# A change to a kernel

A Trainium2 kernel in raw Bass. Each change is traced through the code before it is run; then its result is given, and at the end why.

## The inputs

From the reference program:

~~~python
kernel_name = 'mk_cond_resid_d4_seqx_r8_7f0c8b'
~~~

The reference program's inputs, by name, type and shape:

~~~text
x: float32 [32, 32, 256]
itok_B_0_7: int32 [32]
itok_Bx257_0_4111: int32 [32, 257]
itok_B_37_3939: int32 [32]
itok_B_1_198: int32 [32]
itok_B_0_6: int32 [32]
L0_cond_weights: float32 [8, 32, 32]
L1_cond_Wq: float32 [256, 256]
L1_cond_Wk: float32 [128, 256]
L1_cond_Wv: float32 [128, 256]
L1_cond_Wo: float32 [256, 256]
L1_cond_q_norm_scale: float32 [32]
L1_cond_k_norm_scale: float32 [32]
L1_cond_k_blocks: float32 [4112, 4, 16, 32]
L1_cond_v_blocks: float32 [4112, 4, 16, 32]
L2_cond_weights: float32 [200, 32, 32]
L3_cond_W: float32 [256, 256]
L3_cond_A: float32 [8, 16, 256]
L3_cond_Bm: float32 [8, 256, 16]
L3_cond_scalings: float32 [8]
~~~

## The kernel

This version passes the check below. Parts that the changes do not touch are left out, as marked.

~~~python
import concourse.bass as bass
from concourse import mybir
from contextlib import ExitStack
F32 = mybir.dt.float32
I32 = mybir.dt.int32
ALU = mybir.AluOpType
ACT = mybir.ActivationFunctionType
AX_X = mybir.AxisListType.X
P = 128
B, T, D = 32, 32, 256
G, HPG, HD = 4, 2, 32
H = G * HPG
BLOCK, NBLK, NPHYS = 16, 257, 4112
WINDOW = 128
SCALE = 256.0 ** -0.5
EPS = 1e-6
NT = B * T // P
BPT = P // T
HT = NT // 2
NJ = 4
NCH = NJ + 1
# ... lines 22 to 29 stand in the diff
E_ = HD + 1
VAT = G * HD
ROW = VAT + G * E_
WQ = NCH * T
BIG = 1e30
# ... lines 35 to 52 left out
def program(nc, x, ints, consts, fdata, table12, kv, w0, w2, wqkv, wo, w3, ball, out):
    kv_tok = nc.dram_tensor("kv_tok", (B * T + P, ROW), F32, kind="Internal").ap()
    w2_b = nc.dram_tensor("w2_b", (B, T * T), F32, kind="Internal").ap()
# ... lines 56 to 59 left out
    with ctx:
        def sb(name, shape, dt=F32):
            return ctx.enter_context(nc.sbuf_tensor(name, shape, dt))
# ... lines 63 to 66 left out
        fd = sb("fd", [P, 65])
        ones = sb("ones", [P, P])
        xs = sb("xs", [P, NT, D])
        wqkv_sb = sb("wqkv_sb", [P, 2, 512])
# ... lines 71 to 81 stand in the diff
        q = sb("q", [P, NT, D])
# ... lines 83 to 89 stand in the diff
        sq = sb("sq", [P, HT, D])
        yn = sb("yn", [P, HT, D])
        tc_ = sb("tc", [P, HT, D])
        ts_ = sb("ts", [P, HT, D])
        st = sb("st", [P, 4, 5, HT * H])
        cosT = sb("cosT", [P, NT, 16])
        sinT = sb("sinT", [P, NT, 16])
        sc1 = sb("sc1", [P, 4, 16])
        CC = sb("CC", [P, NT, 4, 16])
        SS = sb("SS", [P, NT, 4, 16])
        m3 = sb("m3", [P, B])
# ... lines 101 to 104 left out
        it = sb("it", [P, 1], I32)
        i0 = sb("i0", [P, NT], I32)
# ... lines 107 to 109 left out
        lo = sb("lo", [P, 2, NT])
        keep = sb("keep", [P, 2, NT])
# ... lines 112 to 114 left out
        tw = sb("tw", [P, TWW], I32)
# ... lines 116 to 119 left out
        qe = sb("qe", [P, 9, 4])
        qp = sb("qp", [P, T, 4])
        qi = sb("qi", [P, T])
# ... lines 123 to 133 left out
        lw = sb("lw", [P, NSLOT * BLOCK])
        vp = sb("vp", [P, 704])
        shf = sb("shf", [P, 37])
        vv = sb("vv", [P, NJ * T + 2 + T])
        vs = sb("vs", [P, NJ * T + 2 + T])
# ... lines 139 to 159 stand in the diff
        w0_sem = [sem(f"w0_{i}") for i in range(NT)]
        q_sem = [sem(f"quad_{i}") for i in range(NT)]
        ov_sem = [sem(f"ov_{i}") for i in range(NT)]
        out_sem = [sem(f"out_{i}") for i in range(2)]
        block = ctx.enter_context(nc.Block())
        def C(name):
            a, w = C_AT[name]
            return cst[:, a:a + w]
        def I(name):
            a, w = I_AT[name]
            return ii[:, a:a + w]
        ident = C("ident")
        def over(t, start, *dims):
            return bass.AP(tensor=t.tensor, offset=t.offset + start, ap=[list(t.ap[0])] + [list(d) for d in dims])
        def half_of(n):
            return slice(HT * n, HT * n + HT)
        def rope_operands(n):
            nh, half, a = (G, n, 2) if n < 2 else (H, n - 2, 0)
            tiles = half_of(half)
            at = D // 2 if n == 1 else 0
            def heads(t, at=0):
                return t[:, :, at:at + nh * HD].rearrange("p i (h d) -> p i h d", d=HD)
            def table(t):
                return t[:, tiles, a:a + 2, :].rearrange("p i a d -> p i (a d)").unsqueeze(2)\
                    .broadcast_to([P, HT, nh, HD])
            raw, rot = (heads(kvr[:, tiles, :]), heads(kvn[:, tiles, :])) if n < 2 else (heads(q[:, tiles, :]),) * 2
            inv = st[:, n, 3, 0:nh * HT].rearrange("p (i h) -> p i h", h=nh).unsqueeze(3)\
                .broadcast_to([P, HT, nh, HD])
            if n < 2:
                sqv = heads(sq, at)
            elif n == 2:
# ... lines 191 to 198 stand in the diff
            sp.dma_start(cst[:, :], consts).then_inc(S["consts"], 16)
            for half in range(2):
                sp.dma_start(xs[:, half_of(half), :], x_rows[:, half_of(half), :]).then_inc(x_sem[half], 16)
# ... lines 202 to 210 stand in the diff
                sp.wait_ge(S["ve"], HT * (half + 1))
                sp.dma_start(kv_tok[0:B * T, :].rearrange("(i p) c -> p i c", p=P)[:, half_of(half), :],
                             kvn[:, half_of(half), :]).then_inc(S["kvs"], 16)
# ... lines 214 to 221 stand in the diff
                sp.wait_ge(S["ye"], m + 1)
                sp.dma_start(out_rows[:, m, :], res[:, m % 2, :]).then_inc(out_sem[m % 2], 16)
            for j in range(2):
                sp.wait_ge(out_sem[j], 16 * NT // 2)
        @block.gpsimd
        def _(pool):
# ... lines 228 to 230 left out
            def load_w0(i):
                gather(w0bd[:, i, :], w0, i0[:, i:i + 1], w0_sem[i])
            def load_quads(i):
                gather(kvw[:, i, 0:NJ, :].rearrange("p j c -> p (j c)"), quads, qidx[:, i:i + 1], q_sem[i])
            def overlay(i):
                pool.wait_ge(q_sem[i], 16)
# ... lines 237 to 243 stand in the diff
            for i in range(NT):
                load_w0(i)
            gather(w2r[:, :], w2, I("condb")[0:B], S["w2g"])
# ... lines 247 to 280 stand in the diff
        def _(act):
            act.dma_start(wqkv_sb[:, :, :], wqkv).then_inc(S["wqkv"], 16)
            act.dma_start(fd[:, :], fdata).then_inc(S["fdata"], 16)
            act.wait_ge(S["trig"], 1)
            nc.scalar.activation(sinT[:, :, :], sinT[:, :, :], ACT.Sin).then_inc(S["sin"], 1)
            nc.scalar.activation(cosT[:, :, :], cosT[:, :, :], ACT.Sin, bias=C("halfpi"), scale=-1.0)\
                .then_inc(S["sin"], 1)
            nc.scalar.activation(warm[:, 0:1], C("halfpi"), ACT.Sqrt)
# ... lines 289 to 299 stand in the diff
                act.wait_ge(S["qp"], i + 1)
                acopy(q[:, i, :], ps[4 + i % 2][:, 0:256]).then_inc(S["qe"], 1)
            def squares(n):
                raw, _rot, _y, _tc, _ts, _cc, _ss, _inv, sqv = rope_operands(n)
                act.wait_ge(S["kve" if n < 2 else "qe"], HT * (n % 2 + 1))
                nc.scalar.activation(sqv, raw, ACT.Square).then_inc(S["sqs"], 1)
            def x2a_out(i):
# ... lines 307 to 387 stand in the diff
            def link(ins):
                chain[0] += 1
                ins.then_inc(S["dch"], 1)
                dve.wait_ge(S["dch"], chain[0])
            v = nc.vector
            v.memset(ones[:, :], 1.0).then_inc(S["msd"], 1)
# ... lines 394 to 405 left out
            link(v.tensor_scalar(ia[:, NT + 3:], I("kvr"), 15, None, ALU.bitwise_and))
# ... lines 407 to 461 left out
            v.tensor_tensor(bidx[:, :], b_x, b_m, ALU.add).then_inc(S["bi"], 1)
            v.tensor_copy(qidx[:, :], qit[:, 0:NT]).then_inc(S["qi"], 1)
# ... lines 464 to 479 left out
            v.scalar_tensor_tensor(out=lwt[:, :], in0=red[:, 2, :], scalar=red[:, 1, 0:1], in1=C("orow")[0:NU],
                                   op0=ALU.max, op1=ALU.add).then_inc(S["lw"], 1)
            dve.wait_ge(S["wr"], 2)
            v.tensor_scalar(am[:, :, :].rearrange("p s b -> p (s b)"), twr, wu, red[:, 0, 1:2], ALU.is_equal,
                            ALU.mult).then_inc(S["lw"], 1)
# ... lines 485 to 515 stand in the diff
                        link(v.tensor_tensor(a, a, mean, ALU.mult))
                        link(v.tensor_scalar(a, a, -0.5 * fold, 1.5 * fold, ALU.mult, ALU.add))
# ... lines 518 to 525 stand in the diff
            d1, own_at = oh[:, 4:8], WINDOW - 3
            old = vp[:, 0:NJ * T * 4].rearrange("p (j s k) -> p j s k", j=NJ, s=T)
            v.tensor_tensor(old, over(lw[:, :], 0, (1, NJ), (4, T), (4, 4)), over(oh4, 0, (0, NJ), (0, T), (1, 4)),
                            ALU.mult)
            sh = vp[:, NJ * T * 4:NJ * T * 4 + 37 * 4].rearrange("p (t k) -> p t k", k=4)
# ... lines 531 to 538 stand in the diff
            edge, old2 = vv[:, NJ * T:NJ * T + 2], over(vv[:, :], 0, (T, 2))
            t2 = tiny[:, 4:6]
            link(v.scalar_tensor_tensor(out=t2, in0=edge, scalar=0.5, in1=C("bndc"), op0=ALU.is_lt, op1=ALU.mult))
            link(v.tensor_tensor(t2, t2, edge, ALU.add))
            link(v.tensor_tensor(t2, t2, old2, ALU.subtract))
            link(v.tensor_tensor(t2, t2, fix[:, :], ALU.mult))
            link(v.tensor_tensor(old2, old2, t2, ALU.add))
            link(v.tensor_scalar(vs[:, :], vv[:, :], 0.5, SKIP, ALU.is_lt, ALU.mult))
            link(v.scalar_tensor_tensor(out=vs[:, :], in0=vv[:, :], scalar=-1.0, in1=vs[:, :], op0=ALU.add,
                                        op1=ALU.add))
# ... lines 549 to 612 stand in the diff
                m = n - 2
# ... lines 614 to 637 stand in the diff
            tr = nc.tensor.transpose
            def x_transpose(i):
                if i % HT == 0:
                    pe.wait_ge(x_sem[i // HT], 16)
                if i >= 2:
                    pe.wait_ge(S["x0s"], i - 1)
                for c in range(2):
                    mm(ps[2 * (i % 2) + c][:, 0:P], xs[:, i, c * P:(c + 1) * P], ident, is_transpose=True, start=True,
                       stop=False)
            def mix(i):
                pe.wait_ge(w0_sem[i], 16)
                for c in range(2):
# ... lines 650 to 665 stand in the diff
            mix(0)
            pe.wait_ge(S["wqkv"], 16)
# ... lines 668 to 676 stand in the diff
                           tile_position=(0, 32 * k))
                    mm(ps[6][0:NU, 0:NU], ones[:, 0:NU], dw[:, :, :].rearrange("p k b -> p (k b)"), start=True,
                       stop=True).then_inc(S["wr"], 1)
                    pe.wait_ge(S["dg"], 2)
                    mm(ps[7][0:NU, 0:TWW * B], ones[:, 0:NU], dtw[:, :, :].rearrange("p s b -> p (s b)"),
                       start=True, stop=True).then_inc(S["wr"], 1)
                if i + 2 < NT:
                    x_transpose(i + 2)
                if i == 5:
                    pe.wait_ge(S["lw"], 2)
                    for s in range(NSLOT):
                        for c in range(BPT):
                            at = B * s + NT * c
                            last = mm(ps[7][32 * c:32 * c + 32, BLOCK * s:BLOCK * s + BLOCK],
                                      am[:, :, :].rearrange("p s b -> p (s b)")[:, at:at + 32], lwt[:, :],
# ... lines 692 to 699 stand in the diff
                if i == 0:
                    pe.wait_ge(S["x0s"], NT)
                    pe.wait_ge(S["lw"], 2)
                if i == 1:
                    pe.wait_ge(S["lke"], 1)
                for c in range(2):
                    last = tr(ps[6 + i % 2][:, c * P:(c + 1) * P], x0T[:, i, c, :], ident)
                last.then_inc(S["xkp"], 1)
            def x0_mixed(i):
# ... lines 709 to 713 left out
                for c in range(2):
                    bank, rows = ps[2 * (i % 2) + c][:, 0:P], x0k[:, i, c * P:(c + 1) * P]
                    last = mm(bank, rows, w2bd[:, i, :], start=True, stop=True)
# ... lines 717 to 721 left out
                x0_mixed(i)
            def q_transposes(i, bank):
                for k in range(2):
                    for h in range(HPG):
# ... lines 726 to 843 stand in the diff
    def put(name, a):
        o, w = C_AT[name]
        c[:, o:o + w] = a
    put("ident", np.eye(P))
# ... lines 848 to 855 left out
    half = HD // 2
# ... lines 857 to 870 left out
def kernel(**inputs):
# ... lines 872 to 877 left out
        return np.repeat(v.reshape(NT, BPT).T, T, axis=0)
# ... lines 879 to 884 left out
    ints = np.concatenate([tok(kvl), col(kvl[batch]), row(kvl[BPT * (np.arange(B) % NT) + np.arange(B) // NT]), np.ones((P, NT + 1), np.int32), col(NROW * batch),
# ... lines 886 to 895 left out
    fdata = np.concatenate([np.broadcast_to(a["L1_cond_q_norm_scale"][None, :], (P, HD)),
                            np.broadcast_to(a["L1_cond_k_norm_scale"][None, :], (P, HD)),
                            np.repeat(a["L3_cond_scalings"], 16)[:, None]], axis=1)
    def blocks(w):
        full = np.zeros((w.shape[0], BPT, HD, BPT, HD), np.float32)
        for j in range(BPT):
            full[:, j, :, j, :] = w
        return full.reshape(-1, P)
    def split(w):
# ... lines 905 to 912 stand in the diff
        "table12": windows, "kv": kvc.reshape(NPHYS * BLOCK, ROW),
        "w0": blocks(a["L0_cond_weights"]), "w2": a["L2_cond_weights"].reshape(-1, T * T),
        "wqkv": wqkv, "wo": wo, "w3": w3,
# ... lines 916 to 926 left out
~~~

## The check

Each version is built for the chip and then run in the instruction-level simulator with its race detector on. The run must end, and the outputs must be finite and agree with the reference within bounds. A version can fail by a data race, a semaphore race, a deadlock, NaN or inf, wrong values, a read of memory that it has not written, or a refusal by the build. The simulator fills memory that was never written with NaN and refuses most reads of bytes that still belong to an earlier tile.

## Change 1, to the kernel above

~~~diff
--- before.py
+++ after.py
@@ -22,8 +22,6 @@
 NW = 3
 NSLOT = 11
 TWW = 12
-GP = G // 2
-KQ = 4
 PADF = 8
 NROW = NBLK + PADF + TWW
 NU = NW * B
@@ -71,11 +69,11 @@
         w3_sb = sb("w3_sb", [P, 2, 384])
         ball_sb = sb("ball_sb", [P, D])
         w0bd = sb("w0bd", [P, NT, P])
-        wo_sb = w0bd[:, :, :].rearrange("p i f -> p (i f)").rearrange("p (k f) -> p k f", k=KQ)
+        wo_sb = sb("wo_sb", [P, HPG, D])
         w2r = sb("w2r", [B, T * T])
-        w2d = sb("w2d", [P, B, T])
+        w2d = sb("w2d", [P, NT * 2, T])
         w2bd = sb("w2bd", [P, NT, P])
-        w2q = sb("w2q", [P, B, P])
+        w2dd = sb("w2dd", [P, NT * 2, P])
         x0T = sb("x0T", [P, NT, 2, P])
         x0k = xs
         x2a = sb("x2a", [P, NT, 2, P])
@@ -83,7 +81,7 @@
         kvn = sb("kvn", [P, NT, ROW])
         kvw = sb("kvw", [P, NT, NCH, ROW])
         bnd = sb("bnd", [P, ROW])
-        KT = sb("KT", [P, 2, NCH * P])
+        KT = sb("KT", [P, 2, BPT, WQ])
         qT = sb("qT", [P, NT, HPG, P])
         kvr = qT[:, :, :, :].rearrange("p i h t -> p i (h t)")
         mask = sb("mask", [P, NT, WQ])
@@ -139,21 +137,21 @@
         vt = sb("vt", [P, NCH, T])
         oidx = sb("oidx", [P, NCH, NT], I32)
         sm = sb("sm", [P, H, WQ])
-        pr = sb("pr", [P, GP, NCH, 2 * HPG, T])
+        pr = sb("pr", [P, G, NCH, HPG, T])
         mn = sb("mn", [P, 2, H])
-        PT = sb("PT", [P, 2, GP, NCH, P])
-        rs = sb("rs", [P, BPT, GP])
-        o_sb = sb("o_sb", [P, 2, BPT, GP, HD])
-        om = sb("om", [P, KQ, 2, T])
+        PT = sb("PT", [P, 2, G, NCH, HPG * T])
+        rs = sb("rs", [P, H])
+        o_sb = sb("o_sb", [P, 2, 2, P])
+        om = sb("om", [P, 2, 2, HPG, T])
         x2T = sq[:, 0:2, :].rearrange("p k (c s) -> p k c s", c=2)
         res = sq[:, 2:4, :]
         xaT = dtw[:, 0:8, :].rearrange("p (k c) b -> p k (c b)", k=2)
         pp = ctx.enter_context(nc.psum_tensor("pp", [P, 8, 512], F32))
         ps = [pp[:, i, :] for i in range(8)]
-        KT_BANK, OM_BANK, X_BANK = 4, 5, 6
-        O_AT, OM_AT, Y_AT, XA_AT = WQ * HPG, P, P, P
-        names = ("ints consts fdata wqkv wo w3 ball msd msp i0 it tw dg qi bi bndg kvs w2g w2i w2s w2dl w2bd w2q "
-                 "wr lw lk lke oi mask trig sin x0p x0s kvp kve ve qp qe sqs ss rt cck ccq half rot xkp xke xap x2e "
+        O_BANK, Y_BANK, X_BANK = 4, 6, 7
+        K_AT, OM_AT, XA_AT = WQ * HPG, 256, 256
+        names = ("ints consts fdata wqkv wo w3 ball msd msp i0 it tw dg qi bi bndg kvs w2g w2i w2s w2dl w2bd w2dd "
+                 "wr lw lk lke oi mask trig sin x0p x0s kp kve vp ve qp qe sqs ss rt cc rot xkp xke xap x2e "
                  "qtp qte ktp kte sp smn ex pt ob on omp ome x2p x2d yap yae yp ye dch").split()
         S = {n: sem(n) for n in names}
         x_sem = [sem(f"x_{i}") for i in range(2)]
@@ -191,8 +189,7 @@
                 sqv = over(pr[:, :, :, :, :], 0, (D, HT), (HD, H), (1, HD))
             else:
                 sqv = over(sm[:, :, :], 0, (D, HT), (HD, H), (1, HD))
-            tsv = over(PT[:, :, :, :, :], 0, (D, HT), (HD, H), (1, HD)) if n == 2 else heads(ts_, at)
-            return raw, rot, heads(yn, at), heads(tc_, at), tsv, table(CC), table(SS), inv, sqv
+            return raw, rot, heads(yn, at), heads(tc_, at), heads(ts_, at), table(CC), table(SS), inv, sqv
         @block.sync
         def _(sp):
             sp.dma_start(ii[:, :], ints).then_inc(S["ints"], 16)
@@ -202,9 +199,11 @@
             sp.wait_ge(S["w2i"], 1)
             sp.dma_start(w2_b, w2r[:, :]).then_inc(S["w2s"], 16)
             sp.wait_ge(S["w2s"], 16)
-            for k in range(KQ):
-                sp.dma_start(w2d[32 * k:32 * k + 32, :, :], w2_b.rearrange("b (c d) -> c b d", c=T))\
-                    .then_inc(S["w2dl"], 16)
+            w2_of = w2_b.rearrange("(m h k) (c d) -> h k c m d", h=2, k=2, c=T)
+            for b in range(BPT):
+                for k in range(2):
+                    sp.dma_start(w2d[32 * b:32 * b + 32, :, :].rearrange("p (m k) d -> p k m d", k=2)[:, k, :, :],
+                                 w2_of[b // HPG, k]).then_inc(S["w2dl"], 16)
             sp.wait_ge(S["msd"], 3)
             for half in range(2):
                 sp.wait_ge(S["rot"], half + 1)
@@ -214,8 +213,7 @@
                 if half == 0:
                     sp.wait_ge(S["bndg"], 16)
                     sp.dma_start(kv_tok[B * T:B * T + P, :], bnd[:, :]).then_inc(S["kvs"], 16)
-            sp.wait_ge(S["x0p"], NT)
-            sp.dma_start(wo_sb, wo).then_inc(S["wo"], 16)
+            sp.dma_start(wo_sb[:, :, :], wo).then_inc(S["wo"], 16)
             sp.dma_start(w3_sb[:, :, :], w3).then_inc(S["w3"], 16)
             sp.dma_start(ball_sb[:, :], ball).then_inc(S["ball"], 16)
             for m in range(NT):
@@ -237,7 +235,7 @@
                 for j in range(NCH):
                     gather(kvw[:, i, j, :], kv_tok, oidx[:, j, i:i + 1], ov_sem[i],
                            bounds_check=B * T + P - 1, oob_is_err=False)
-            nc.gpsimd.memset(w2q[:, :, :], 0.0).then_inc(S["msp"], 1)
+            nc.gpsimd.memset(w2dd[:, :, :], 0.0).then_inc(S["msp"], 1)
             pool.wait_ge(S["it"], 1)
             gather(tw[:, :], table12, it[:, 0:1], S["tw"])
             pool.wait_ge(S["i0"], 1)
@@ -247,34 +245,16 @@
             pool.wait_ge(S["bi"], 1)
             gather(bnd[:, :], kv, bidx[:, 0:1], S["bndg"])
             pool.wait_ge(S["qi"], 1)
-            for i in range(2):
-                load_quads(i)
+            load_quads(0)
             pool.wait_ge(S["w2g"], 16)
             nc.gpsimd.tensor_scalar(over(w2r[:, :], 0, (T + 1, T)), over(w2r[:, :], 0, (T + 1, T)), 1.0, None, ALU.add)\
                 .then_inc(S["w2i"], 1)
-            pool.wait_ge(S["cck"], 2)
-            raw, _rot, _y, tc, tsn, cc, ss, _inv, _sq = rope_operands(1)
-            pool.wait_ge(S["kve"], NT)
-            nc.gpsimd.tensor_tensor(tc, raw, cc, ALU.mult).then_inc(S["half"], 1)
-            nc.gpsimd.tensor_tensor(tsn, raw, ss, ALU.mult).then_inc(S["half"], 1)
-            for dst, src in ((CC, cosT), (SS, sinT)):
-                nc.gpsimd.tensor_tensor(dst[:, :, 0:2, :], src[:, :, :].unsqueeze(2).broadcast_to([P, NT, 2, 16]),
-                                        sc1[:, 0:2, :].unsqueeze(1).broadcast_to([P, NT, 2, 16]), ALU.mult)\
-                    .then_inc(S["ccq"], 1)
-            for i in range(2, 4):
-                load_quads(i)
-            raw, _rot, _y, tc, tsn, cc, ss, _inv, _sq = rope_operands(2)
-            pool.wait_ge(S["ccq"], 2)
-            pool.wait_ge(S["qe"], HT)
-            nc.gpsimd.tensor_tensor(tsn, raw, ss, ALU.mult).then_inc(S["half"], 1)
-            for i in range(4, 6):
+            for i in range(1, NT):
                 load_quads(i)
             pool.wait_ge(S["oi"], 1)
             pool.wait_ge(S["kvs"], 48)
             for i in range(NT):
                 overlay(i)
-                if i + 6 < NT:
-                    load_quads(i + 6)
         def acopy(dst, src):
             return nc.scalar.activation(dst, src, ACT.Copy)
         @block.scalar
@@ -289,11 +269,13 @@
             def x0T_out(i):
                 act.wait_ge(S["x0p"], i + 1)
                 acopy(x0T[:, i, :, :], pp[:, 2 * (i % 2):2 * (i % 2) + 2, 0:P]).then_inc(S["x0s"], 1)
-            def kv_out(i):
-                act.wait_ge(S["kvp"], i + 1)
+            def k_out(i):
+                act.wait_ge(S["kp"], i + 1)
+                acopy(kvr[:, i, 0:VAT], ps[4 + i % 2][:, 0:VAT]).then_inc(S["kve"], 1)
+            def v_out(i):
+                act.wait_ge(S["vp"], i + 1)
                 if i == 0:
                     act.wait_ge(S["msd"], 3)
-                acopy(kvr[:, i, 0:VAT], ps[4 + i % 2][:, 0:VAT]).then_inc(S["kve"], 1)
                 acopy(kvn[:, i, VAT:].rearrange("p (g e) -> p g e", e=E_)[:, :, 0:HD],
                       ps[4 + i % 2][:, VAT:256].rearrange("p (g d) -> p g d", d=HD)).then_inc(S["ve"], 1)
             def q_out(i):
@@ -307,81 +289,81 @@
                 act.wait_ge(S["xap"], i + 1)
                 acopy(x2a[:, i, :, :], pp[:, 2 * (i % 2):2 * (i % 2) + 2, 0:P]).then_inc(S["x2e"], 1)
             def root(n):
-                nh = G if n < 2 else H
                 act.wait_ge(S["ss"], n + 1)
-                nc.scalar.activation(st[:, n, 1, 0:nh * HT], st[:, n, 0, 0:nh * HT], ACT.Sqrt).then_inc(S["rt"], 1)
+                if n == 1:
+                    nc.scalar.activation(st[:, 0:2, 1, 0:G * HT], st[:, 0:2, 0, 0:G * HT], ACT.Sqrt)\
+                        .then_inc(S["rt"], 2)
+                else:
+                    nc.scalar.activation(st[:, n, 1, :], st[:, n, 0, :], ACT.Sqrt).then_inc(S["rt"], 1)
             x0T_out(0)
             for i in range(1, NT):
                 x0T_out(i)
-                kv_out(i - 1)
+                k_out(i - 1)
                 if i == HT:
                     squares(0)
-            kv_out(NT - 1)
+            k_out(NT - 1)
             squares(1)
-            root(0)
-            for i in range(HT):
+            for i in range(NT):
+                v_out(i)
+            root(1)
+            for i in range(NT):
                 q_out(i)
-                if i == 2:
-                    root(1)
-            squares(2)
-            for i in range(HT, NT):
-                q_out(i)
+                if i == HT - 1:
+                    squares(2)
             squares(3)
-            act.wait_ge(S["w2dl"], 64)
+            act.wait_ge(S["w2dl"], 128)
             act.wait_ge(S["msd"], 2)
             for b in range(BPT):
                 rows = slice(32 * b, 32 * b + 32)
                 acopy(w2bd[rows, :, rows],
-                      w2d[rows, :, :].rearrange("p (i b) t -> p i b t", b=BPT)[:, :, b, :]).then_inc(S["w2bd"], 1)
+                      w2d[rows, :, :].rearrange("p (i k) t -> p i k t", k=2)[:, :, b % 2, :]).then_inc(S["w2bd"], 1)
             for i in range(NT):
                 act.wait_ge(S["xkp"], i + 1)
                 acopy(x0k[:, i, :], ps[6 + i % 2][:, 0:256]).then_inc(S["xke"], 1)
                 if i >= 1:
                     x2a_out(i - 1)
+                if i == 4:
+                    root(2)
             x2a_out(NT - 1)
-            root(2)
             act.wait_ge(S["msp"], 1)
-            for k in range(KQ):
+            for k in range(BPT):
                 rows = slice(32 * k, 32 * k + 32)
-                acopy(w2q[rows, :, rows], w2d[rows, :, :]).then_inc(S["w2q"], 1)
+                acopy(w2dd[rows, :, rows], w2d[rows, :, :]).then_inc(S["w2dd"], 1)
             for c in range(2):
                 act.wait_ge(S["qtp"], 2 * c + 2)
-                acopy(qT[:, 2 * c:2 * c + 2, :, :].rearrange("p i h t -> p (i h t)"), ps[6 + c][:, 0:512])\
+                acopy(qT[:, 2 * c:2 * c + 2, :, :].rearrange("p i h t -> p (i h t)"), ps[4 + c][:, 0:512])\
                     .then_inc(S["qte"], 2)
-            root(3)
             nc.scalar.activation(warm[:, 1:2], C("halfpi"), ACT.Exp)
             def kt_out(n):
                 act.wait_ge(S["ktp"], n + 1)
-                acopy(KT[:, n % 2, :], pp[:, KT_BANK:KT_BANK + 2, :].rearrange("p k c -> p (k c)")[:, 0:NCH * P])\
-                    .then_inc(S["kte"], 1)
+                acopy(KT[:, n % 2, :, :], pp[:, 0:BPT, K_AT:K_AT + WQ]).then_inc(S["kte"], 1)
             def exponential(n, h):
                 act.wait_ge(S["smn"], H * n + h + 1)
                 if h == 0 and n >= 1:
-                    act.wait_ge(S["pt"], GP * n)
-                nc.scalar.activation(pr[:, h // 4, :, h % 4, :], sm[:, h, :].rearrange("p (c s) -> p c s", s=T),
+                    act.wait_ge(S["pt"], 2 * n)
+                nc.scalar.activation(pr[:, h // HPG, :, h % HPG, :], sm[:, h, :].rearrange("p (c s) -> p c s", s=T),
                                      ACT.Exp, bias=mn[:, n % 2, h:h + 1], scale=-1.0).then_inc(S["ex"], 1)
             def y_evacuated(m):
                 act.wait_ge(S["yp"], m + 1)
                 if m >= 2:
                     act.wait_ge(out_sem[m % 2], 16 * (m // 2))
-                acopy(res[:, m % 2, :], ps[X_BANK][:, Y_AT:Y_AT + 256]).then_inc(S["ye"], 1)
+                acopy(res[:, m % 2, :], ps[Y_BANK][:, 0:256]).then_inc(S["ye"], 1)
             def om_evacuated(m):
                 act.wait_ge(S["omp"], m + 1)
-                acopy(om[:, :, :, :], ps[OM_BANK][:, OM_AT:OM_AT + 256].rearrange("p (b k t) -> p k b t", b=2, k=KQ))\
+                acopy(om[:, :, :, :, :].rearrange("p k b h t -> p (k b h t)"), ps[Y_BANK][:, OM_AT:OM_AT + 256])\
                     .then_inc(S["ome"], 1)
             kt_out(0)
-            for n in range(NT + 3):
+            for n in range(NT + 2):
                 m = n - 2
                 for h in range(H):
                     if n < NT:
                         exponential(n, h)
-                    if h == 1:
-                        if m >= 1:
-                            y_evacuated(m - 1)
-                        if 0 <= m < NT:
-                            om_evacuated(m)
+                    if h == 0 and m >= 0:
+                        om_evacuated(m)
                 if n + 1 < NT:
                     kt_out(n + 1)
+                if m >= 0:
+                    y_evacuated(m)
         @block.vector
         def _(dve):
             chain = [0]
@@ -485,31 +467,34 @@
             dve.wait_ge(S["fdata"], 16)
             link(v.tensor_scalar(sc1[:, :, :].rearrange("p a b -> p (a b)"), fd[:, 0:64], 1.0, None, ALU.add))
             dve.wait_ge(S["sin"], 2)
-            for dst, src in ((CC, cosT), (SS, sinT)):
-                v.tensor_tensor(dst[:, :, 2:4, :], src[:, :, :].unsqueeze(2).broadcast_to([P, NT, 2, 16]),
-                                sc1[:, 2:4, :].unsqueeze(1).broadcast_to([P, NT, 2, 16]), ALU.mult)\
-                    .then_inc(S["cck"], 1)
-            dve.wait_ge(S["cck"], 2)
+            def tables(a):
+                for dst, src in ((CC, cosT), (SS, sinT)):
+                    v.tensor_tensor(dst[:, :, a:a + 2, :], src[:, :, :].unsqueeze(2).broadcast_to([P, NT, 2, 16]),
+                                    sc1[:, a:a + 2, :].unsqueeze(1).broadcast_to([P, NT, 2, 16]), ALU.mult)\
+                        .then_inc(S["cc"], 1)
+                dve.wait_ge(S["cc"], 4 if a == 0 else 2)
+            tables(2)
             def rope(n, stages=range(6)):
                 raw, rot, y, tc, tsn, cc, ss, inv, sqv = rope_operands(n)
                 nh = G if n < 2 else H
-                mean, root, a, inv_, f = (st[:, n, k, 0:nh * HT] for k in range(5))
                 fold = 1.0 if n < 2 else -SCALE
                 for stage in stages:
                     if stage == 0:
+                        a = st[:, n, 2, 0:nh * HT]
                         dve.wait_ge(S["sqs"], n + 1)
                         link(v.tensor_reduce(a.rearrange("p (i h) -> p i h", h=nh), sqv, AX_X, ALU.add))
-                        v.tensor_scalar(mean, a, 1.0 / HD, EPS, ALU.mult, ALU.add).then_inc(S["ss"], 1)
+                        v.tensor_scalar(st[:, n, 0, 0:nh * HT], a, 1.0 / HD, EPS, ALU.mult, ALU.add).then_inc(S["ss"], 1)
                     elif stage == 1:
-                        ins = v.tensor_tensor(tc, raw, cc, ALU.mult)
-                        if 2 not in stages:
-                            link(ins)
+                        dve.wait_ge(S["kve" if n < 2 else "qe"], HT * (n % 2 + 1))
+                        v.tensor_tensor(tc, raw, cc, ALU.mult)
                     elif stage == 2:
                         link(v.tensor_tensor(tsn, raw, ss, ALU.mult))
                     elif stage == 3:
                         v.tensor_tensor(y[:, :, :, 0:16], tc[:, :, :, 0:16], tsn[:, :, :, 16:32], ALU.subtract)
                         link(v.tensor_tensor(y[:, :, :, 16:32], tc[:, :, :, 16:32], tsn[:, :, :, 0:16], ALU.add))
                     elif stage == 4:
+                        both = (0, 2) if n < 2 else (n, n + 1)
+                        mean, root, a, inv_, f = (st[:, both[0]:both[1], k, 0:nh * HT] for k in range(5))
                         dve.wait_ge(S["rt"], n + 1)
                         link(v.reciprocal(f, root))
                         link(v.tensor_tensor(a, f, f, ALU.mult))
@@ -518,8 +503,7 @@
                         link(v.tensor_tensor(inv_, f, a, ALU.mult))
                     else:
                         v.tensor_tensor(rot, y, inv, ALU.mult).then_inc(S["rot"], 1)
-            rope(0)
-            rope(1, (0,))
+            rope(0, (1, 2, 3, 0))
             dve.wait_ge(S["lk"], 1)
             v.tensor_scalar(lw[:, :], ps[7][:, 0:NSLOT * BLOCK], 0.0, None, ALU.max).then_inc(S["lke"], 1)
             dve.wait_ge(S["lke"], 1)
@@ -531,8 +515,9 @@
             link(v.tensor_tensor(sh, over(lw[:, :], own_at, (1, 37), (4, 4)), over(oh4, 0, (0, 37), (1, 4)), ALU.mult))
             v.tensor_reduce(vv[:, 0:NJ * T].rearrange("p (j s) -> p j s", j=NJ), old, AX_X, ALU.add)
             link(v.tensor_reduce(shf[:, :], sh, AX_X, ALU.add))
-            dve.wait_ge(S["half"], 2)
-            rope(1, (3, 4, 5))
+            rope(1, (0, 1, 2, 3, 4))
+            rope(0, (5,))
+            rope(1, (5,))
             own = vp[:, 0:(T + 2) * 4].rearrange("p (t k) -> p t k", k=4)
             link(v.tensor_tensor(own, over(shf[:, :], 0, (1, T + 2), (1, 4)), over(d1, 0, (0, T + 2), (1, 4)), ALU.mult))
             link(v.tensor_reduce(vv[:, NJ * T:], own, AX_X, ALU.add))
@@ -549,64 +534,55 @@
             v.transpose(vt[:, 0:NJ, :].rearrange("p j s -> p (j s)"), vs[:, 0:NJ * T])
             link(v.transpose(vt[:, NJ, :], vs[:, NJ * T + 2:]))
             v.tensor_copy(oidx[:, :, :], vt[:, :, 0:NT]).then_inc(S["oi"], 1)
-            dve.wait_ge(S["ccq"], 2)
-            rope(2, (0, 1))
-            dve.wait_ge(S["half"], 3)
-            rope(2, (3, 4, 5))
-            for i in range(NT):
-                v.tensor_scalar(mask[:, i, 0:NJ * T], C("r"), lo[:, 1, i:i + 1], BIG, ALU.is_lt, ALU.mult)
-            link(v.tensor_copy(mask[:, :, NJ * T:], C("ownm").unsqueeze(1).broadcast_to([P, NT, T])))
-            link(v.tensor_scalar(mask[:, :, NJ * T - 1], d4, 0.0, BIG, ALU.is_equal, ALU.mult))
-            for j in range(2):
-                v.tensor_tensor(mask[:, :, T * j], mask[:, :, T * j], keep[:, j, :], ALU.mult).then_inc(S["mask"], 1)
-            v.tensor_scalar(m3[:, :], I("adapt"), C("aid"), fd[:, 64:65], ALU.is_equal, ALU.mult)
-            rope(3, (0,))
-            dve.wait_ge(S["w3"], 16)
-            for c in range(2):
-                ins = v.tensor_tensor(w3_sb[:, c, c * P:(c + 1) * P], w3_sb[:, c, c * P:(c + 1) * P], ident, ALU.add)
-            link(ins)
+            tables(0)
+            rope(2)
+            def masks(tiles):
+                count = tiles.stop - tiles.start
+                for i in range(tiles.start, tiles.stop):
+                    v.tensor_scalar(mask[:, i, 0:NJ * T], C("r"), lo[:, 1, i:i + 1], BIG, ALU.is_lt, ALU.mult)
+                link(v.tensor_copy(mask[:, tiles, NJ * T:], C("ownm").unsqueeze(1).broadcast_to([P, count, T])))
+                link(v.tensor_scalar(mask[:, tiles, NJ * T - 1], d4[:, tiles], 0.0, BIG, ALU.is_equal, ALU.mult))
+                for j in range(2):
+                    v.tensor_tensor(mask[:, tiles, T * j], mask[:, tiles, T * j], keep[:, j, tiles], ALU.mult)\
+                        .then_inc(S["mask"], 1)
+            masks(slice(0, 2))
             def minima(n):
                 for h in range(H):
                     dve.wait_ge(S["sp"], 2 * n + 1 + h // 4)
-                    if h == 0 and n == 0:
-                        dve.wait_ge(S["mask"], 2)
-                    elif h == 0:
+                    if h == 0:
+                        dve.wait_ge(S["mask"], 2 if n < 2 else 4)
+                    if h == 0 and n >= 1:
                         dve.wait_ge(S["ex"], H * n)
                     v.tensor_tensor_reduce(
                         out=sm[:, h, :], in0=ps[h // HPG][:, WQ * (h % HPG):WQ * (h % HPG) + WQ],
                         in1=mask[:, n, :], scale=1.0, scalar=FAR, op0=ALU.add, op1=ALU.min,
                         accum_out=mn[:, n % 2, h:h + 1]).then_inc(S["smn"], 1)
-            def transposes(n, gp):
-                dve.wait_ge(S["ex"], H * n + 4 * gp + 4)
+            def transposes(n, part):
+                groups = slice(2 * part, 2 * part + 2)
+                dve.wait_ge(S["ex"], H * n + 4 * part + 4)
                 if n >= 2:
-                    dve.wait_ge(S["ob"], n - 1)
-                v.transpose(PT[:, n % 2, gp, :, :].rearrange("p c s -> p (c s)"),
-                            pr[:, gp, :, :, :].rearrange("p c a s -> p (c a s)")).then_inc(S["pt"], 1)
+                    dve.wait_ge(S["ob"], 2 * (n - 1))
+                v.transpose(PT[:, n % 2, groups, :, :].rearrange("p g c s -> p (g c s)"),
+                            pr[:, groups, :, :, :].rearrange("p g c a s -> p (g c a s)")).then_inc(S["pt"], 1)
             def x2_added(m):
                 dve.wait_ge(S["x2p"], m + 1)
                 if m >= 2:
                     dve.wait_ge(S["yp"], m - 1)
-                v.tensor_tensor(x2T[:, m % 2, :, :].rearrange("p c (k s) -> p c k s", k=2),
-                                pp[:, X_BANK:X_BANK + 2, 0:P].rearrange("p k (c s) -> p c k s", c=2),
-                                x2a[:, m, :, :].rearrange("p c (k s) -> p c k s", k=2), ALU.add).then_inc(S["x2d"], 1)
+                v.tensor_tensor(x2T[:, m % 2, :, :].rearrange("p c t -> p (c t)"), ps[X_BANK][:, 0:256],
+                                x2a[:, m, :, :].rearrange("p c t -> p (c t)"), ALU.add).then_inc(S["x2d"], 1)
             def normalised(n):
-                dve.wait_ge(S["ob"], n + 1)
+                dve.wait_ge(S["ob"], 2 * (n + 1))
                 if n >= 2:
                     dve.wait_ge(S["omp"], n - 1)
-                o = [pp[64 * j:64 * j + 64, 0:BPT, O_AT:O_AT + GP * 2 * E_]
-                     .rearrange("p b (g e) -> p b g e", g=GP)[:, :, :, E_ * j:E_ * j + E_] for j in range(2)]
-                rows = [slice(64 * j, 64 * j + 64) for j in range(2)]
-                for j in range(2):
-                    ins = v.reciprocal(rs[rows[j], :, :], o[j][:, :, :, HD])
-                link(ins)
-                for j in range(2):
-                    v.tensor_tensor(o_sb[rows[j], n % 2, :, :, :], o[j][:, :, :, 0:HD],
-                                    rs[rows[j], :, :].unsqueeze(3).broadcast_to([64, BPT, GP, HD]), ALU.mult)\
-                        .then_inc(S["on"], 1)
+                o = pp[:, O_BANK:O_BANK + 2, 0:G * E_].rearrange("p k (g e) -> p k g e", e=E_)
+                inv = rs[:, :].rearrange("p (k g) -> p k g", k=2)
+                link(v.reciprocal(inv, o[:, :, :, HD]))
+                v.tensor_tensor(o_sb[:, n % 2, :, :].rearrange("p k (g d) -> p k g d", d=HD), o[:, :, :, 0:HD],
+                                inv.unsqueeze(3).broadcast_to([P, 2, G, HD]), ALU.mult).then_inc(S["on"], 1)
             def adapters_masked(m):
                 dve.wait_ge(S["yap"], m + 1)
                 v.tensor_tensor(xaT[:, m % 2, :].rearrange("p (b t) -> p b t", b=BPT),
-                                ps[X_BANK + 1][:, XA_AT:XA_AT + P].rearrange("p (b t) -> p b t", b=BPT),
+                                ps[X_BANK][:, XA_AT:XA_AT + P].rearrange("p (b t) -> p b t", b=BPT),
                                 m3[:, BPT * m:BPT * m + BPT].unsqueeze(2).broadcast_to([P, BPT, T]),
                                 ALU.mult).then_inc(S["yae"], 1)
             for n in range(NT + 2):
@@ -614,24 +590,35 @@
                 if n < NT:
                     minima(n)
                 if n == 0:
-                    rope(3, (1, 2))
+                    rope(3, (0, 1))
+                if n == 1:
+                    rope(3, (3,))
                 if n < NT:
                     transposes(n, 0)
                 if m >= 0:
                     x2_added(m)
                 if n < NT:
                     transposes(n, 1)
+                if m >= 0:
+                    adapters_masked(m)
                 if n == 0:
-                    rope(3, (3, 4, 5))
+                    rope(3, (2,))
+                    masks(slice(2, NT))
+                    v.tensor_scalar(m3[:, :], I("adapt"), C("aid"), fd[:, 64:65], ALU.is_equal, ALU.mult)
+                if n == 1:
+                    rope(3, (4, 5))
+                    dve.wait_ge(S["w3"], 16)
+                    for c in range(2):
+                        ins = v.tensor_tensor(w3_sb[:, c, c * P:(c + 1) * P], w3_sb[:, c, c * P:(c + 1) * P], ident,
+                                              ALU.add)
+                    link(ins)
                 if 1 <= n <= NT:
                     normalised(n - 1)
                 if n == 1:
                     for c in range(2):
                         dve.wait_ge(S["qtp"], HT + 2 * c + 2)
                         v.tensor_copy(qT[:, HT + 2 * c:HT + 2 * c + 2, :, :].rearrange("p i h t -> p (i h t)"),
-                                      ps[X_BANK + c][:, 0:512]).then_inc(S["qte"], 2)
-                if m >= 0:
-                    adapters_masked(m)
+                                      ps[X_BANK - c][:, 0:512]).then_inc(S["qte"], 2)
         @block.tensor
         def _(pe):
             mm = nc.tensor.matmul
@@ -650,16 +637,16 @@
                     last = mm(ps[2 * (i % 2) + c][:, 0:P], xs[:, i, c * P:(c + 1) * P], w0bd[:, i, :], start=False,
                               stop=True)
                 last.then_inc(S["x0p"], 1)
-            def project(i, cols, done):
+            def project(i, at, cols, width, done):
                 for c in range(2):
-                    last = mm(ps[4 + i % 2][:, 0:256], x0T[:, i, c, :], wqkv_sb[:, c, cols:cols + 256],
+                    last = mm(ps[4 + i % 2][:, at:at + width], x0T[:, i, c, :], wqkv_sb[:, c, cols:cols + width],
                               start=(c == 0), stop=(c == 1))
                 last.then_inc(S[done], 1)
-            def project_kv(i):
-                pe.wait_ge(S["x0s"], i + 1)
-                if i >= 2:
-                    pe.wait_ge(S["ve"], i - 1)
-                project(i, 256, "kvp")
+            def keep_busy(bank, count):
+                for _ in range(count):
+                    mm(ps[bank][:, 0:P], ones[:, :], ones[:, :], start=True, stop=True)
+            pe.wait_ge(S["msd"], 1)
+            keep_busy(5, 14)
             pe.wait_ge(S["consts"], 16)
             for i in range(2):
                 x_transpose(i)
@@ -668,9 +655,11 @@
             for i in range(NT):
                 if i + 1 < NT:
                     mix(i + 1)
-                project_kv(i)
+                pe.wait_ge(S["x0s"], i + 1)
+                if i >= 2:
+                    pe.wait_ge(S["kve"], i - 1)
+                project(i, 0, 256, VAT, "kp")
                 if i == 0:
-                    pe.wait_ge(S["msd"], 1)
                     pe.wait_ge(S["dg"], 1)
                     for k in range(NW):
                         mm(ps[6][32 * k:32 * k + 32, P:P + 1], C("seld"), wsel[:, 1, k:k + 1], start=True, stop=True,
@@ -692,8 +681,11 @@
                                       start=True, stop=True, tile_position=(0, 32 * c))
                     last.then_inc(S["lk"], 1)
             for i in range(NT):
+                pe.wait_ge(*((S["kve"], NT - 1 + i) if i < 2 else (S["ve"], i - 1)))
+                project(i, VAT, 256 + VAT, VAT, "vp")
+            for i in range(NT):
                 pe.wait_ge(*((S["ve"], NT - 1 + i) if i < 2 else (S["qe"], i - 1)))
-                project(i, 0, "qp")
+                project(i, 0, 0, 256, "qp")
             def x0_rows(i):
                 if i >= 2:
                     pe.wait_ge(S["xke"], i - 1)
@@ -726,118 +718,120 @@
                         last = tr(ps[bank][:, (2 * k + h) * P:(2 * k + h + 1) * P],
                                   q[:, i + k, h * P:(h + 1) * P], ident)
                 last.then_inc(S["qtp"], 2)
+            pe.wait_ge(S["qe"], NT)
+            keep_busy(5, 16)
             pe.wait_ge(S["rot"], 3)
-            pe.wait_ge(S["xke"], NT)
             for c in range(2):
-                q_transposes(2 * c, X_BANK + c)
+                q_transposes(2 * c, 4 + c)
             def keys(n):
                 pe.wait_ge(ov_sem[n], 16 * NCH)
                 if n == 0:
-                    pe.wait_ge(S["qe"], NT)
+                    pe.wait_ge(S["x2e"], NT)
+                else:
+                    pe.wait_ge(S["smn"], H * n)
                 for j in range(NCH):
-                    if j == NJ and n >= 3:
-                        pe.wait_ge(S["ome"], n - 2)
-                    last = tr(ps[KT_BANK + j // NJ][:, P * (j % NJ):P * (j % NJ) + P], kvw[:, n, j, 0:VAT], ident)
+                    for b in range(BPT):
+                        rows = slice(32 * b, 32 * b + 32)
+                        last = mm(ps[b][:, K_AT + T * j:K_AT + T * j + T], kvw[rows, n, j, 0:VAT], ident[rows, rows],
+                                  is_transpose=True, start=True, stop=True, tile_position=(32 * b, 0))
                 last.then_inc(S["ktp"], 1)
             def scores(n):
                 pe.wait_ge(S["kte"], n + 1)
                 if n % 2 == 0:
                     pe.wait_ge(S["qte"], n + 2)
-                if n == 0:
-                    pe.wait_ge(S["x2e"], NT)
-                else:
-                    pe.wait_ge(S["smn"], H * n)
-                if n >= 2:
-                    pe.wait_ge(S["on"], 2 * (n - 1))
-                for gp in range(GP):
+                for part in range(2):
                     for a in range(HPG):
-                        for g in range(2 * gp, 2 * gp + 2):
+                        for g in range(2 * part, 2 * part + 2):
                             for b in range(BPT):
                                 rows, cols = slice(32 * g, 32 * g + 32), slice(32 * b, 32 * b + 32)
-                                keys_of = KT[rows, n % 2, :].rearrange("p (c s) -> p c s", c=NCH)[:, :, cols]
-                                last = mm(ps[g][cols, WQ * a:WQ * a + WQ], qT[rows, n, a, cols], keys_of,
-                                          start=True, stop=True, tile_position=(32 * g, 32 * b))
+                                last = mm(ps[g][cols, WQ * a:WQ * a + WQ], qT[rows, n, a, cols],
+                                          KT[rows, n % 2, b, :], start=True, stop=True,
+                                          tile_position=(32 * g, 32 * b))
                     last.then_inc(S["sp"], 1)
-            def pv(n):
-                pe.wait_ge(S["smn"], H * min(n + 2, NT))
-                for gp in range(GP):
-                    pe.wait_ge(S["pt"], GP * n + gp + 1)
-                    at, o_at = VAT + 2 * E_ * gp, O_AT + 2 * E_ * gp
-                    for c in range(NCH):
-                        for b in range(BPT):
-                            rows = slice(32 * b, 32 * b + 32)
-                            last = mm(ps[b][:, o_at:o_at + 2 * E_], PT[rows, n % 2, gp, c, :],
-                                      kvw[rows, n, c, at:at + 2 * E_], start=(c == 0), stop=(c == NCH - 1),
-                                      tile_position=(32 * b, 0))
-                last.then_inc(S["ob"], 1)
+            def pv(n, g):
+                if g % 2 == 0:
+                    pe.wait_ge(S["pt"], 2 * n + g // 2 + 1)
+                if g == 0 and n == 0:
+                    pe.wait_ge(S["qte"], HT)
+                if g == 0 and n >= 1:
+                    pe.wait_ge(S["on"], n)
+                at = VAT + E_ * g
+                for c in range(NCH):
+                    for b in range(BPT):
+                        rows, half = slice(32 * b, 32 * b + 32), 64 * (b // 2)
+                        last = mm(ps[O_BANK + b % 2][half:half + 64, E_ * g:E_ * g + E_], PT[rows, n % 2, g, c, :],
+                                  kvw[rows, n, c, at:at + E_], start=(c == 0), stop=(c == NCH - 1),
+                                  tile_position=(32 * b, half))
+                if g % 2 == 1:
+                    last.then_inc(S["ob"], 1)
             def o_mixed(m):
-                pe.wait_ge(S["on"], 2 * (m + 1))
+                pe.wait_ge(S["on"], m + 1)
                 if m == 0:
-                    pe.wait_ge(S["w2q"], KQ)
+                    pe.wait_ge(S["w2dd"], BPT)
                 else:
-                    pe.wait_ge(S["ome"], m)
-                for h in range(2):
-                    for k in range(2):
-                        at = OM_AT + P * h
-                        last = mm(ps[OM_BANK][64 * k:64 * k + 64, at:at + P],
-                                  o_sb[:, m % 2, 2 * k + h, :, :].rearrange("p g d -> p (g d)"),
-                                  w2q[:, BPT * m + 2 * k + h, :], start=True, stop=True, tile_position=(0, 64 * k))
+                    pe.wait_ge(S["ye"], m)
+                for k in range(2):
+                    last = mm(ps[Y_BANK][:, OM_AT + P * k:OM_AT + P * k + P], o_sb[:, m % 2, k, :],
+                              w2dd[:, 2 * m + k, :], start=True, stop=True)
                 last.then_inc(S["omp"], 1)
             def x2_out(m):
                 pe.wait_ge(S["ome"], m + 1)
                 if m == 0:
                     pe.wait_ge(S["wo"], 16)
-                    pe.wait_ge(S["qte"], NT)
                 else:
-                    pe.wait_ge(S["ye"], m)
                     pe.wait_ge(S["yae"], m)
                 for c in range(2):
-                    for k in range(KQ):
-                        for b2 in range(2):
-                            rows = slice(64 * b2, 64 * b2 + 64)
-                            last = mm(ps[X_BANK + b2][:, 64 * c:64 * c + 64], wo_sb[rows, k, c * P:(c + 1) * P],
-                                      om[rows, k, :, :].rearrange("p b t -> p (b t)"), start=(k == 0),
-                                      stop=(k == KQ - 1), tile_position=(64 * b2, 0))
+                    for h in range(HPG):
+                        last = mm(ps[X_BANK][:, c * P:(c + 1) * P], wo_sb[:, h, c * P:(c + 1) * P],
+                                  om[:, :, :, h, :].rearrange("p k b t -> p b k t"), start=(h == 0),
+                                  stop=(h == HPG - 1))
                 last.then_inc(S["x2p"], 1)
             def adapters(m):
                 pe.wait_ge(S["x2d"], m + 1)
                 for c in range(2):
-                    last = mm(ps[X_BANK + 1][:, XA_AT:XA_AT + P], w3_sb[:, c, 256:384], x2T[:, m % 2, c, :],
+                    last = mm(ps[X_BANK][:, XA_AT:XA_AT + P], w3_sb[:, c, 256:384], x2T[:, m % 2, c, :],
                               start=(c == 0), stop=(c == 1))
                 last.then_inc(S["yap"], 1)
             def y_out(m):
+                if m >= 1:
+                    pe.wait_ge(S["ye"], m)
                 for c in range(2):
-                    mm(ps[X_BANK][:, Y_AT:Y_AT + 256], x2T[:, m % 2, c, :], w3_sb[:, c, 0:256], start=(c == 0),
-                       stop=False)
+                    mm(ps[Y_BANK][:, 0:256], x2T[:, m % 2, c, :], w3_sb[:, c, 0:256], start=(c == 0), stop=False)
             def y_done(m):
                 if m == 0:
                     pe.wait_ge(S["ball"], 16)
                 pe.wait_ge(S["yae"], m + 1)
-                mm(ps[X_BANK][:, Y_AT:Y_AT + 256], xaT[:, m % 2, :], ball_sb[:, :], start=False, stop=True)\
+                mm(ps[Y_BANK][:, 0:256], xaT[:, m % 2, :], ball_sb[:, :], start=False, stop=True)\
                     .then_inc(S["yp"], 1)
             keys(0)
             for n in range(NT + 2):
                 m = n - 2
                 if n < NT:
                     scores(n)
-                if m >= 1:
-                    y_done(m - 1)
                 if m >= 0:
                     o_mixed(m)
+                if 1 <= n <= NT:
+                    pv(n - 1, 0)
+                    pv(n - 1, 1)
+                if n + 1 < NT:
+                    keys(n + 1)
+                if n < 2:
+                    keep_busy(Y_BANK, 20 if n == 0 else 8)
+                if m >= 0:
+                    x2_out(m)
+                if 1 <= n <= NT:
+                    pv(n - 1, 2)
+                if m >= 0:
+                    adapters(m)
+                    y_out(m)
+                if 1 <= n <= NT:
+                    pv(n - 1, 3)
                 if n == 1:
                     pe.wait_ge(S["rot"], 4)
                     for c in range(2):
-                        q_transposes(HT + 2 * c, X_BANK + c)
-                if n + 1 < NT:
-                    keys(n + 1)
+                        q_transposes(HT + 2 * c, X_BANK - c)
                 if m >= 0:
-                    x2_out(m)
-                if 1 <= n <= NT:
-                    pv(n - 1)
-                if m >= 0:
-                    adapters(m)
-                    y_out(m)
-            y_done(NT - 1)
+                    y_done(m)
 def _constants(np):
     p = np.arange(P)
     c = np.zeros((P, NC_), np.float32)
@@ -905,8 +899,7 @@
         return w.reshape(2, P, -1).transpose(1, 0, 2)
     wq = a["L1_cond_Wq"].reshape(G, HPG, HD, D).transpose(1, 0, 2, 3).reshape(H * HD, D)
     wqkv = split(np.concatenate([wq, a["L1_cond_Wk"], a["L1_cond_Wv"]], axis=0).T)
-    wo = a["L1_cond_Wo"].T.reshape(GP, 2, HPG, HD, D).transpose(0, 3, 1, 2, 4).reshape(P // 2, KQ, D)
-    wo = np.concatenate([wo, wo], axis=0)
+    wo = a["L1_cond_Wo"].T.reshape(G, HPG, HD, D).transpose(0, 2, 1, 3).reshape(P, HPG, D)
     w3 = split(np.concatenate([a["L3_cond_W"].T, a["L3_cond_A"].reshape(P, D).T], axis=1))
     arrays = {
         "x": a["x"].reshape(B * T, D), "ints": ints, "consts": _constants(np), "fdata": fdata,
~~~

### Trace

1. The hunks in order.
- Constants: `GP` and `KQ` go.
- SBUF: `wo_sb` becomes its own tensor; `w2d` is halved, `w2q` becomes `w2dd`; `KT`, `pr`, `PT`, `o_sb`, `om` and `rs` are reshaped.
- Banks: `O_BANK` 4 and 5, `Y_BANK` 6, `X_BANK` 7, `K_AT` 320. Semaphores `kp`, `vp`, `cc` and `w2dd` are new; `kvp`, `cck`, `ccq`, `half` and `w2q` go.
- `rope_operands`: `tsn` is always in `ts_`.
- SP: `w2d` arrives in 8 DMAs; `wo` loads without `x0p`.
- Pool: the rope halves go, `load_quads` is reordered.
- ACT: K and V evacuate apart; `root`, `squares` and qT are re-placed; `y_evacuated` and `om_evacuated` move.
- DVE: `tables`, `rope` stages, `masks`, `transposes`, `normalised` and the main-loop order.
- PE: `keep_busy`, separate K/V projections, new `keys`, `scores`, `pv`, `o_mixed`, `x2_out`, new order.
- Host: `wo` layout.

2. Space. `wo_sb` adds 2*256*4 = 2048 bytes per partition; `w2d` gives back 2048; `w2dd` is 16*128*4 = 8192 against 16384. `KT` stays 5120, `pr` 1280 elements, `PT` 2560, `o_sb` 512, `om` 256. The total falls, so no overflow comes from here.

3. `w2d` loads. `w2_of[b // HPG, k]` has dims (c, m, d) = (32, 8, 32), and the destination takes the same with `m` strided by two. Four b times two k is 8 DMAs, 8*16 = 128, and ACT waits `S["w2dl"], 128`. Count closes.

4. `keep_busy(5, 14)` reads `ones` after `S["msd"], 1`; the memset of `ones` carries the first printed increment. Later bank 5 use is PE's own `project` at i=1, with matmuls completing in order. `keep_busy(5, 16)` follows `S["qe"], NT`, so the last `q_out` read of bank 5 is done. Closed.

5. K/V projection. k at i=2 reuses bank 4 after `kve` >= 1; v at i=0 waits `kve` >= 7 and at i=1 `kve` >= 8; v at i=2 waits `ve` >= 1; q at i=0 waits `ve` >= 7. Each frees the bank being rewritten.

6. PV tiles. b=0 writes bank 4 partitions 0-63, b=1 bank 5 0-63, b=2 bank 4 64-127, b=3 bank 5 64-127. The Trainium skill's PSUM page warns of two row tiles in one bank and quadrant; here the quadrants differ. Keys put row tile b in bank b, and scores put row tile g in bank g. Closed.

7. Rope root handshake, trips 0 to 2. `rope(0, (1, 2, 3, 0))` raises `ss` to 1; `rope(1, ...)` stage 0 to 2. ACT `root(1)` waits `ss` >= 2 and does `.then_inc(S["rt"], 2)`, so `rt` = 2. Stage 4 with n=1 waits `dve.wait_ge(S["rt"], n + 1)` = 2 and covers both halves. `rope(2)` stage 0 takes `ss` to 3; ACT, at `if i == 4: root(2)`, waits 3 and adds 1, so `rt` = 3; stage 4 with n=2 waits 3. These meet.

8. Trip 3. DVE at n=0 calls `rope(3, (0, 1))`, raising `ss` to 4; at n=1 it calls `rope(3, (4, 5))`, whose stage 4 waits `rt` >= 4. Does any ACT line supply the fourth? The diff removes `root(3)` from before the `warm` Exp. The printed new ACT calls are `root(1)` and `root(2)` only. The loop `for n in range(NT + 2)` holds `exponential`, `om_evacuated`, `kt_out` and `y_evacuated`. Does `root(2)` cover both? Its body for n other than 1 is `.then_inc(S["rt"], 1)` over `st[:, n, 1, :]`, one half. The total is 2 + 1 = 3. The wait for 4 has no printed increment to meet it.

9. What stops. DVE hangs in loop n=1 before `normalised(0)`, so `on` stays 0, and the second-half rotation is never issued, so `rot` stays 3. PE at n=1 reaches `pe.wait_ge(S["rot"], 4)` and stands. Before it: `scores(1)` wants `kte` 2; `pv(0, ·)` wants `pt` 1 and 2 and `qte` 4; `keys(2)` wants `smn` 16 from `minima(1)`, which precedes the stall. All arrive, so PE truly gets there. ACT finishes its n=1 exponentials and `kt_out(2)`, then waits at n=2 for `smn` 17. SP waits for `ye`. No cycle is broken by Pool, whose remaining work only feeds `ov_sem`.

10. Could something earlier hang or fault? `minima(0)` waits `mask` >= 2, met by `masks(slice(0, 2))`. `squares(3)` precedes `kt_out(0)` on ACT. `keys(0)` waits `x2e` >= 8, which ACT raises after `root(2)`, and that needs only `rope(2)` stage 0, not PE's later work. PE's `rot` >= 3 needs `rope(2)`, supplied. The path to the stall is open.

11. Another fault on the way. `squares(3)` writes `sqv` in `sm`, and `rope(3, (0, 1))` now comes after `minima(0)`, which writes `sm[:, h, :]` for all eight heads, 1280 elements over the 1024 squares. Is the order closed against that? DVE runs `minima(0)` first, so stage 0 sums masked scores instead of squares. The mean may even be negative, but no printed Sqrt ever reads `st[:, 3, 0]`, so this does not surface before the stall.

12. Bank 6 at m=0. `o_mixed(0)` writes `ps[6][:, 256:512]` waiting `on` >= 1, while DVE copies `ps[X_BANK - 1][:, 0:512]`, the same bank, after `normalised(0)`. `scores(2)` waits only `qte` 4. Nothing printed orders the two. Yet both sides lie behind the stall in step 9, so neither executes.

13. Weighing. The missing fourth `rt` increment is certain on every schedule and stops DVE in n=1 and PE behind it. The overwritten squares give finite or undefined data that never reaches an output, and the bank 6 race lies past the stall. The forecast is a hang at `dve.wait_ge(S["rt"], n + 1)` for n=3.

Verdict before the run: it deadlocks (chance of passing: 3 in 100).

### Result

The version failed with a data race.

~~~text
RaceCondition: Single-core race (core 0)
READ(sm) without proper synchronization with prior op WRITE(sm) which is DVE instruction #120, but this READ is only synchronized with DVE instructions through #119.
Prior Instruction I-822 : DVE TENSOR_TENSOR_REDUCE_ADD_MIN wait:S[s_mask]>=2 out=[dt.float32@sm_set:[[1280, 128], [1, 160]], dt.float32@mn_set:[[16, 128], [1, 1]]] in=[dt.float32@pp_set:[[4096, 128], [1, 160]], dt.float32@mask_set:[[1280, 128], [1, 160]], 300000000000000000000000000000000000000, 1] isa_opcode=174 verify=True op_name=TENSOR_TENSOR_REDUCE_ADD_MIN rd1_en=True subdim=0 shape=CustomDveShape.TTSS imm2=0.0 row=2 perf_max=0 stateful=False 
Current Instruction I-838 : DVE TensorReduce wait:S[s_sqs]>=4 out=[dt.float32@st_set+544:[[640, 128], [1, 32]]] in=[dt.float32@sm_set:[[1280, 128], [32, 32], [1, 32]]] op=AluOpType.add axis=AxisListType.X  update:S[s_dch]++1
~~~

## Trying a fix

Step 11 found the overwrite: I-822 is `minima(0)` writing `sm` (#120), I-838 the `sqs` >= 4 reduction of the squares. Stage 0 must precede `minima(0)`. Steps 8 and 12 name what follows: supply the fourth `rt` and order `o_mixed(0)` behind `qte` 8.

~~~diff
--- before.py
+++ after.py
@@ -334,4 +334,5 @@
                 acopy(qT[:, 2 * c:2 * c + 2, :, :].rearrange("p i h t -> p (i h t)"), ps[4 + c][:, 0:512])\
                     .then_inc(S["qte"], 2)
+            root(3)
             nc.scalar.activation(warm[:, 1:2], C("halfpi"), ACT.Exp)
             def kt_out(n):
@@ -547,4 +548,5 @@
                         .then_inc(S["mask"], 1)
             masks(slice(0, 2))
+            rope(3, (0,))
             def minima(n):
                 for h in range(H):
@@ -591,5 +593,5 @@
                     minima(n)
                 if n == 0:
-                    rope(3, (0, 1))
+                    rope(3, (1,))
                 if n == 1:
                     rope(3, (3,))
@@ -769,4 +771,5 @@
                 if m == 0:
                     pe.wait_ge(S["w2dd"], BPT)
+                    pe.wait_ge(S["qte"], NT)
                 else:
                     pe.wait_ge(S["ye"], m)
~~~

The reduction now reads the squares before `minima(0)`, and its `link` orders the overwrite behind it. `root(3)` waits for `ss` 4, which needs `squares(3)` and `root(2)`, both already issued on ACT, and brings `rt` to 2+1+1 = 4. `qte` reaches 4+4 = 8 from copies that wait on nothing PE issues after that wait. No tensor is added. The main loop past n=0 has not yet run, so a further hidden fault there is the chief risk. Chance of passing: 84 in 100.

The patched version passed the check.

The run confirms that the four hunks together pass; the patched version was not run on a chip. Moving stage 0 cures the `sm` fault, since the squares are summed before the overwrite. No run tested `root(3)` or the `qte` wait alone. Given up is the placement of stage 0 behind `minima(0)`; stages 1 to 5 stay where the change put them.

## Why change 1 failed

The message and the Trainium skill's VectorE page point to the rule: on DVE a same-engine read-after-write needs a wait or an explicit drain. After head 0's write DVE waits on `sp` and `sqs`, PE and ACT counts that do not cover its own writes. Before the change `rope(3, (0,))` stood ahead of the loop, and its `link` ended the read first.

A chip would be harmed too: the squares are overwritten before the sum is formed.

The trace in hindsight. Step 11 had the place but judged it wrongly. "DVE runs `minima(0)` first, so stage 0 sums masked scores" takes issue order on one engine as completion order, and so sees only wrong data. Its closing words, "this does not surface before the stall", are false: the read itself is the race that ends the run. Listing DVE's waits between the first of the writes and the reduce shows `sp` and `sqs` and none on `smn`, which is a race at n=0. Step 13 then ranked the hang first, though step 8's missing `rt` increment stops DVE at n=1, after that read.

The hang of step 8 is real by the printed lines, but no run showed it, since the race ends the run earlier. The same holds for the bank 6 conflict of step 12: it lies behind that stall, and would be open once the stall alone was mended. The patched version closes both along with the race.

To carry over. When a read is moved past instructions of its own engine that write the same bytes, check first that the data it needs is still there, and then that a wait or an explicit drain covers those writes. Here such a wait alone would have ended the race and left the sum wrong, so the read had to move back. Rank faults by which one the run reaches first.
